# A change to a kernel

A Trainium2 kernel in raw Bass. Each change is traced through the code before it is run; then its result is given, and at the end why.

## The inputs

From the reference program:

~~~python
kernel_name = 'mk_macaron_d1_jaxref_r8_9ac9f4'
~~~

The reference program's inputs, by name, type and shape:

~~~text
L0_attn_hidden_states: float32 [4, 256, 512]
L0_attn_in_proj_w: float32 [18560, 512]
L0_attn_conv_w: float32 [10240, 1, 4]
L0_attn_conv_b: float32 [10240]
L0_attn_dt_bias: float32 [128]
L0_attn_D: float32 [128]
L0_attn_norm_w: float32 [8192]
L0_attn_out_proj_w: float32 [512, 8192]
L0_ffn_base_W: float32 [512, 512]
L0_ffn_router_W: float32 [8, 512]
L0_ffn_lora_A: float32 [8, 512, 16]
L0_ffn_lora_B: float32 [8, 16, 512]
~~~

## The kernel

This version passes the check below. Parts that the changes do not touch are left out, as marked.

~~~python
from contextlib import ExitStack
import concourse.bass as bass
from concourse import mybir
F32 = mybir.dt.float32
F32R = mybir.dt.float32r
ALU = mybir.AluOpType
ACT = mybir.ActivationFunctionType
AX = mybir.AxisListType
P = 128
BATCH, SEQ, HID = 4, 256, 512
TOK = BATCH * SEQ
TT = TOK // P
KT = HID // P
NH, HD = 128, 64
NG = 8
GH = NH // NG
CH = P
TAPS = 4
INTER = NH * HD
XT = INTER // NG // P
WPG = 2 + 2 * XT
HALF = 512
HB = HALF // SEQ
STEPS = 2 * XT
UNITS = 4 + STEPS
OUTS = 16
SUMS = STEPS - 2
QUAD = XT // 2
PAIR = SEQ + CH
NE, RANK = 8, 16
LORA = NE * RANK
LN_EPS = 1e-5
RMS_EPS = 1e-5
# ... lines 34 to 37 left out
def place_constants(nc, ctx, m):
    def sb(name, shape, dt=F32):
        return ctx.enter_context(nc.sbuf_tensor(name, shape, dt))
    m.ident = sb("ident", [P, P])
    m.ones = sb("ones", [P, 1])
    m.res = sb("res", [P, TT, HID])
# ... lines 44 to 51 stand in the diff
    m.mv = sb("mv", [P, TT, 2])
    m.bank = [ctx.enter_context(nc.psum_tensor(f"bank{i}", [P, HALF], F32)) for i in range(8)]
class LayerNorm:
    NAMES = ["stats", "mv", "eps", "sqrt", "rstd", "nmr", "xn", "xt", "hhi", "hlo"]
# ... lines 56 to 62 left out
    def variances(self, dve, i):
        nc, m, s = self.nc, self.m, self.s
        first, end = self.batches[i]
# ... lines 66 to 71 left out
    def root(self, act, i):
        act.wait_ge(self.s["eps"], i + 1)
        r = self.rstd[:, slice(*self.batches[i])]
        self.nc.scalar.activation(r, r, ACT.Sqrt).then_inc(self.s["sqrt"], 1)
    def scales(self, dve, i):
        nc, s = self.nc, self.s
        at = slice(*self.batches[i])
# ... lines 79 to 83 left out
    def normalise(self, act, t):
        batch = [first <= t < end for first, end in self.batches].index(True)
        act.wait_ge(self.s["nmr"], batch + 1)
        if t >= 4:
            act.wait_ge(self.s["xt"], t - 3)
        self.nc.scalar.activation(self.xn[:, t % 4, :], self.m.res[:, t, :], ACT.Identity,
                                  scale=self.rstd[:, t:t + 1], bias=self.nmr[:, t:t + 1]).then_inc(self.s["xn"], 1)
    def transpose(self, pe, t):
# ... lines 92 to 94 left out
        for k in range(KT):
            last = self.nc.tensor.transpose(self.m.bank[t % 2][:, k * P:(k + 1) * P],
# ... lines 97 to 109 left out
def three_pass(nc, out, w_hi, w_lo, x_hi, x_lo, first, last):
    nc.tensor.matmul(out, w_hi, x_hi, start=first, stop=False)
    nc.tensor.matmul(out, w_hi, x_lo, start=False, stop=False)
    return nc.tensor.matmul(out, w_lo, x_hi, start=False, stop=last)
def semaphores(nc, ctx, prefix, names):
    return {n: ctx.enter_context(nc.semaphore(f"{prefix}_{n}")) for n in names}
def ffn_phase(nc, m, tag, x_dram, out_dram, base_wt, router_wt, lora_a, lora_b, dt_of=None, ln=None):
    with ExitStack() as ctx:
        def sb(name, shape, dt=F32):
            return ctx.enter_context(nc.sbuf_tensor(f"{tag}_{name}", shape, dt))
# ... lines 120 to 147 left out
        MID_BANK, LT_BANK, WT_BANK = m.bank[2], m.bank[3], m.bank[5]
# ... lines 149 to 409 left out
        def _(pe):
# ... lines 411 to 437 left out
            def transpose_weights(h):
# ... lines 439 to 441 left out
                for t in range(4):
                    last = nc.tensor.transpose(WT_BANK[:, t * P:(t + 1) * P], wide[:, h, t, :], m.ident[:, :])
                last.then_inc(s["wt"], 1)
            def base(t):
# ... lines 446 to 454 left out
                at = slice(t * P, (t + 1) * P)
# ... lines 456 to 458 left out
            def lora_b_products(t):
                h, at = t // 4, slice(t % 4 * P, (t % 4 + 1) * P)
# ... lines 461 to 512 left out
class DtPart:
    def __init__(self, nc, ctx, m, tag, xn, w_dt, dt_bias, ncs_dram, ip):
        def sb(name, shape, dt=F32):
            return ctx.enter_context(nc.sbuf_tensor(f"dt_{name}", shape, dt))
        self.nc, self.m, self.w_dt, self.dt_bias, self.ncs_dram, self.ip = nc, m, w_dt, dt_bias, ncs_dram, ip
# ... lines 518 to 557 left out
    def project(self, pe, h):
        nc, m, s = self.nc, self.m, self.s
        pe.wait_ge(s["w_lo"], 1)
        pe.wait_ge(self.ln.s["hlo"], 4 * h + 4)
        at = slice(h * HALF, (h + 1) * HALF)
        for k in range(KT):
            last = three_pass(nc, m.bank[3 - h][:, :], self.w_hi[:, k, :], self.w_lo[:, k, :],
                              m.h_hi[:, k, at], m.h_lo[:, k, at], k == 0, k == KT - 1)
        last.then_inc(s["dt"], 1)
# ... lines 567 to 589 left out
    def sums_on_dve(self, dve, h):
# ... lines 591 to 599 left out
        for t in range(4):
            at = slice(t * CH, (t + 1) * CH)
# ... lines 602 to 604 left out
        for t in range(4):
            at = slice(t * CH, (t + 1) * CH)
# ... lines 607 to 611 left out
    def transpose_rows(self, pe, h):
        nc, m, s = self.nc, self.m, self.s
        pe.wait_ge(s["cs"], 4 * h + 4)
        for src, bank in ((self.ncs, 4), (self.dt, 6)):
            for t in range(4):
                last = nc.tensor.transpose(m.bank[bank + h][:, t * NH:(t + 1) * NH],
# ... lines 618 to 621 left out
        for i, (dst, bank) in enumerate(((m.ncs, 4), (m.dtt, 6))):
# ... lines 623 to 626 left out
def first(g):
    return isinstance(g, int) and g == 0
# ... lines 629 to 631 left out
    st = u - 4
    return 2 + 2 * (st // 2), st % 2, 2 + st // 2
def w_freed(eng, s, g, w):
# ... lines 635 to 639 left out
    elif p == -2:
        eng.wait_ge(s["proj"], 1 + UNITS * g)
    elif p == -1:
        eng.wait_ge(s["gate"], 1 + STEPS * g)
    elif p < 2:
        eng.wait_ge(s["proj"], 1 + UNITS * g + p + 3)
    elif p % 2 == 0:
        eng.wait_ge(s["proj"], 1 + UNITS * g + 4 + p)
    else:
        eng.wait_ge(s["gate"], 1 + STEPS * g + p - 1)
# ... lines 650 to 655 stand in the diff
            return ctx.enter_context(nc.sbuf_tensor(f"mx_{name}", shape, dt))
        self.nc, self.m, self.w_in, self.conv_w, self.conv_b, self.d_skip = nc, m, w_in, conv_w, conv_b, d_skip
        self.s = semaphores(nc, ctx, "mx", [
            "const_in", "nw_in", "const", "proj", "gate", "xt", "y", "cb", "out", "ss",
            "evac", "th", "tg", "decay", "sq", "yhi", "whi", "wohi", "gcopy", "root",
            "tap", "conv", "mix", "xd", "sg", "ysb", "cbt", "gsum", "outsb", "ms", "inv", "wolo",
# ... lines 662 to 670 left out
        self.cb = sb("cb", [P, 2 + XT])
# ... lines 672 to 685 left out
    def round_w(self, act, g, w):
        act.wait_ge(self.raw_in[w % 3], 16 * (WPG // 3 * g + w // 3 + 1))
        w_freed(act, self.s, g, w)
        self.nc.scalar.activation(self.w_hi[:, w % 3, :, :], self.w_raw[:, w % 3, :, :],
                                  ACT.Copy).then_inc(self.s["whi"], 1)
# ... lines 691 to 694 left out
    def project(self, pe, g, u):
        nc, m, s = self.nc, self.m, self.s
        w, hf, _ = unit_of(u)
        pe.wait_ge(s["wlo"], 1 + WPG * g + w + 1)
        if not (first(g) and u < 2):
            pe.wait_ge(s["tap"], 1 + (TAPS - 1) * (UNITS * g + u - 1))
        at = slice(hf * HALF, (hf + 1) * HALF)
        for k in range(KT):
            last = three_pass(nc, m.bank[u % 2][:, :], self.w_hi[:, w % 3, k, :], self.w_lo[:, w % 3, k, :],
                              m.h_hi[:, k, at], m.h_lo[:, k, at], k == 0, k == KT - 1)
        last.then_inc(s["proj"], 1)
# ... lines 706 to 713 left out
    def evacuate(self, act, g, u):
        s = self.s
        _, _, c = unit_of(u)
        act.wait_ge(s["proj"], 1 + UNITS * g + u + 1)
        if u < 4:
            if not first(g):
                act.wait_ge(s["ysb"], 1 + STEPS * g + u - 3)
        elif u < 8:
            act.wait_ge(s["cb"], 1 + 2 * g + (u - 4) // 2 + 1)
        else:
            act.wait_ge(s["ysb"], 1 + STEPS * g + u - 7)
        self.nc.scalar.activation(self.acc[:, u % 4, :, :],
                                  self.m.bank[u % 2][:, :].rearrange("p (b t) -> p b t", b=HB),
                                  ACT.Identity, bias=self.cb[:, c:c + 1],
                                  scale=self.cw[:, c, TAPS - 1:TAPS]).then_inc(s["evac"], 1)
    def tap(self, dve, g, u, k):
        s = self.s
        _, _, c = unit_of(u)
        if k == 1:
            dve.wait_ge(s["evac"], 1 + UNITS * g + u + 1)
        else:
            dve.wait_ge(s["tap"], 1 + (TAPS - 1) * (UNITS * g + u) + k - 1)
        src = self.m.bank[u % 2][:, :].rearrange("p (b t) -> p b t", b=HB)
        dst = self.acc[:, u % 4, :, k:SEQ]
        self.nc.vector.scalar_tensor_tensor(dst, src[:, :, 0:SEQ - k], self.cw[:, c, TAPS - 1 - k:TAPS - k], dst,
                                            ALU.mult, ALU.add).then_inc(s["tap"], 1)
    def taps(self, dve, g, u):
        for k in range(1, TAPS):
            self.tap(dve, g, u, k)
def mixer_phase(nc, m, ip, norm_w, w_out, ncs_dram, next_ln):
    with ExitStack() as ctx:
        def sb(name, shape, dt=F32):
            return ctx.enter_context(nc.sbuf_tensor(f"mx_{name}", shape, dt))
        s, acc, d_raw, w_hi, w_lo = ip.s, ip.acc, ip.d_raw, ip.w_hi, ip.w_lo
# ... lines 748 to 755 stand in the diff
        gncs = sb("gncs", [P, TT, GH])
        csb = sb("csb", [P, 2, 2, HALF])
        th = sb("th", [P, 2, HALF])
        xd = sb("xd", [P, 2, HB * 2, 2, HD])
# ... lines 760 to 772 stand in the diff
        def loop_groups(eng, group):
# ... lines 774 to 779 stand in the diff
            def load_wo(g, j):
                sp.wait_ge(s["wolo"], 1 + XT * g + max(j - 1, 0))
                sp.dma_start(wo_raw[:, j % 2, :], w_out[g, j, :, :]).then_inc(wo_in[j % 2], 16)
            def load_cs(g, st):
                step_slot_freed(sp, s["decay"], g, st)
                src = ncs_dram[g, st // 2, :, st % 2, :].partition_broadcast(P)
                sp.dma_start(csb[:, st % 2, :, :], src).then_inc(cs_in[st % 2], 16)
            def load_norm_w(g):
                sp.wait_ge(s["wolo"], 1 + XT * g)
                sp.dma_start(nw[:, :], norm_w[g, :, :]).then_inc(s["nw_in"], 16)
# ... lines 790 to 797 left out
            def group(g, more):
                for st in range(STEPS):
# ... lines 800 to 807 left out
                    if st % 2 == 1 and (st + 1) // 2 < XT:
# ... lines 809 to 811 left out
                if more:
                    load_late(g + 1)
# ... lines 814 to 820 stand in the diff
                rows = csb[:, i, :, :].rearrange("p h (b l) -> p (h b) l", b=HB)
                nc.gpsimd.affine_select(out=rows[:, :, 0:CH], in_=rows[:, :, 0:CH], compare_op=ALU.is_ge, fill=MASKED,
                                        base=0, pattern=[[0, 2 * HB], [1, CH]],
                                        channel_multiplier=-1).then_inc(s["masked0"], 1)
                step_slot_freed(pool, s["y"], g, st)
                nc.gpsimd.affine_select(out=mix[:, i, :, :, :].rearrange("p h b l -> p (h b) l")[:, :, SEQ:PAIR],
                                        in_=rows[:, :, CH:SEQ], compare_op=ALU.is_ge, fill=MASKED,
                                        base=0, pattern=[[0, 2 * HB], [1, CH]],
                                        channel_multiplier=-1).then_inc(s["masked1"], 1)
# ... lines 830 to 842 stand in the diff
                pool.wait_ge(s["sq"], 1 + STEPS * g + st + 1)
                if st >= 4:
                    pool.wait_ge(s["ssum"], 1 + SUMS * g + st - 3)
                nc.gpsimd.tensor_tensor(ssum[:, i, :], ssum[:, i, :], sq[:, i, :], ALU.add).then_inc(s["ssum"], 1)
            mask_diagonals(0, 0)
            ip.remainder_w(pool, 0, 3)
            def group(g, more):
                for st in range(STEPS + 1):
                    if st + 1 < STEPS:
                        mask_diagonals(g, st + 1)
                    elif st + 1 == STEPS and more:
                        mask_diagonals(g + 1, 0)
                    if st >= 1:
                        gate_y(g, st - 1)
                    if st + 4 < WPG:
# ... lines 858 to 881 stand in the diff
            def tanh_conv(g, u):
                act.wait_ge(s["tap"], 1 + (TAPS - 1) * (UNITS * g + u + 1))
                act.wait_ge(s["conv"], 1 + UNITS * g + max(u - 1, 0))
                nc.scalar.activation(th[:, u % 2, :], acc[:, u % 4, :, :].rearrange("p b t -> p (b t)"),
                                     ACT.Tanh).then_inc(s["th"], 1)
            def decay_from_first(g, st):
                i, j, hf = st % 2, st // 2, st % 2
                act.wait_ge(s["masked0"], 1 + STEPS * g + st + 1)
# ... lines 890 to 895 left out
            def decay_from_second(g, st):
                i, j, hf = st % 2, st // 2, st % 2
                act.wait_ge(s["masked1"], 1 + STEPS * g + st + 1)
                for b in range(HB):
                    for hd in range(2):
                        tile, head = 2 * (HB * hf + b) + 1, 2 * j + hd
                        last = nc.scalar.activation(mix[:, i, hd, b, SEQ:PAIR], mix[:, i, hd, b, SEQ:PAIR], ACT.Exp,
                                                    bias=gncs[:, tile, head:head + 1], scale=-1.0)
                last.then_inc(s["decay"], 1)
            def tanh_gate(g, st):
# ... lines 906 to 933 stand in the diff
            evacuate(0, 2)
            decay_from_first(0, 0)
            evacuate(0, 3)
            tanh_conv(0, 2)
            decay_from_second(0, 0)
            ip.round_w(act, 0, 3)
# ... lines 940 to 947 stand in the diff
                    if not here and more:
                        act.wait_ge(s["const"], 1 + 5 * (g + 1) + 3)
                    if here or more:
                        decay_from_first(gn, stn)
                    if st + 4 < WPG:
# ... lines 953 to 1009 stand in the diff
                dve.wait_ge(s["th"], 1 + UNITS * g + u + 1)
                a = acc[:, u % 4, :, :].rearrange("p b t -> p (b t)")
                nc.vector.scalar_tensor_tensor(a, th[:, u % 2, :], 1.0, a, ALU.add, ALU.mult).then_inc(s["conv"], 1)
            def keep_bc(g, hf):
                dve.wait_ge(s["cb"], 1 + 2 * g + hf + 1)
                dve.wait_ge(s["mix"], 1 + STEPS * g)
                banks = Y_BANK if hf == 0 else O_BANK
                for b in range(HB):
                    last = nc.vector.tensor_copy(cbt[:, hf, b, :], banks[b][:, 0:PAIR])
                last.then_inc(s["cbt"], 1)
            def make_mix(g, st):
                i, hf = st % 2, st % 2
# ... lines 1022 to 1026 left out
                nc.vector.tensor_tensor(a, a, both, ALU.mult).then_inc(s["mix"], 1)
            def scale_x(g, st):
                i, j, hf = st % 2, st // 2, st % 2
                dve.wait_ge(s["xt"], 1 + STEPS * g + st + 1)
                dve.wait_ge(s["y"], 1 + STEPS * g + max(st - 1, 0))
                nc.vector.tensor_tensor(
                    xd[:, i, :, :, :], T_BANK[:, :].rearrange("p (t h c) -> p t h c", h=2, c=HD),
                    gdt[:, 4 * hf:4 * hf + 4, 2 * j:2 * j + 2].unsqueeze(3).to_broadcast([P, 4, 2, HD]),
                    ALU.mult).then_inc(s["xd"], 1)
# ... lines 1036 to 1045 stand in the diff
                a = sg[:, st % 2, :]
# ... lines 1047 to 1072 stand in the diff
                nc.vector.tensor_copy(gncs[:, :, :], m.ncs[:, :, bass.ds(g * GH, GH)]).then_inc(s["const"], 1)
            def head_constants(g):
                dve.wait_ge(s["xd"], 1 + STEPS * g)
                dve.wait_ge(s["ysb"], 1 + STEPS * g)
                nc.vector.tensor_scalar(dh[:, :], d_raw[:, :], 0.5, None, ALU.mult).then_inc(s["const"], 1)
                nc.vector.tensor_scalar(gdt[:, :, :], m.dtt[:, :, bass.ds(g * GH, GH)], 0.5, None,
                                        ALU.mult).then_inc(s["const"], 1)
# ... lines 1080 to 1082 left out
            silu_conv(0, 0)
            silu_conv(0, 1)
            taps(0, 2)
            taps(0, 3)
            silu_conv(0, 2)
# ... lines 1088 to 1187 stand in the diff
                    nc.tensor.matmul(banks[b][:, 0:SEQ], bb[:, 0:CH], cc, start=True, stop=True)
                    last = nc.tensor.matmul(banks[b][:, SEQ:PAIR], bb[:, CH:SEQ], cc[:, CH:SEQ],
                                            start=True, stop=True)
                last.then_inc(s["cb"], 1)
# ... lines 1192 to 1198 stand in the diff
                                               acc[:, st % 4, t // 2, t % 2 * CH:(t % 2 + 1) * CH], m.ident[:, :])
                last.then_inc(s["xt"], 1)
            def project_gate(g, st):
                w, hf = 3 + 2 * (st // 2), st % 2
                pe.wait_ge(s["wlo"], 1 + WPG * g + w + 1)
                pe.wait_ge(s["sg"], 1 + STEPS * g + st)
                at = slice(hf * HALF, (hf + 1) * HALF)
                for k in range(KT):
                    last = three_pass(nc, G_BANK[:, :], w_hi[:, w % 3, k, :], w_lo[:, w % 3, k, :],
                                      m.h_hi[:, k, at], m.h_lo[:, k, at], k == 0, k == KT - 1)
                last.then_inc(s["gate"], 1)
            def mix_tokens(g, st):
# ... lines 1211 to 1215 left out
                else:
                    pe.wait_ge(s["ysb"], 1 + STEPS * g + st - 1)
                for b in range(HB):
                    c0 = b * SEQ
                    for hd in range(2):
                        rows = slice(hd * HD, (hd + 1) * HD)
                        nc.tensor.matmul(Y_BANK[i][rows, c0:c0 + SEQ], xd[:, i, 2 * b, hd, :],
                                         mix[:, i, hd, b, 0:SEQ], start=True, stop=False)
                    for hd in range(2):
                        rows = slice(hd * HD, (hd + 1) * HD)
# ... lines 1226 to 1247 stand in the diff
                for t in range(4):
                    last = nc.tensor.matmul(T_BANK[:, 4 * hf + t:4 * hf + t + 1], ssum[:, hf, t * P:(t + 1) * P],
                                            m.ones[:, :], start=True, stop=True)
                last.then_inc(s["ss"], 1)
# ... lines 1252 to 1291 stand in the diff
    with ExitStack() as ctx:
        place_constants(nc, ctx, m)
        ip = InProj(nc, ctx, m, w_in, conv_w, conv_b, d_skip)
# ... lines 1295 to 1299 left out
def kernel(**inputs):
# ... lines 1301 to 1304 left out
    tiles = a["attn_in_proj_w"].reshape(-1, P, KT, P).transpose(0, 3, 2, 1)
# ... lines 1306 to 1311 left out
    arrays = {
# ... lines 1313 to 1319 left out
        "norm_w": a["attn_norm_w"].reshape(NG, XT, P).transpose(0, 2, 1),
        "w_out": a["attn_out_proj_w"].T.reshape(NG, XT, P, HID),
        "base_wt": a["ffn_base_W"].T.reshape(KT, P, HID).transpose(1, 0, 2).reshape(P, KT * HID),
        "router_wt": a["ffn_router_W"].T.reshape(KT, P, NE).transpose(1, 0, 2),
        "lora_a": a["ffn_lora_A"].transpose(1, 0, 2).reshape(KT, P, LORA).transpose(1, 0, 2),
# ... lines 1325 to 1331 stand in the diff
    out = nc.dram_tensor("out", (TOK, HID), F32, kind="ExternalOutput").ap()
    program(nc, ncs_dram=ncs_dram, out=out, **aps)
    r = run_bass_kernel_spmd(nc, [{f"in_{k}": v for k, v in arrays.items()}], core_ids=[0])
    return r.results[0]["out"].reshape(BATCH, SEQ, HID)
~~~

## The check

Each version is built for the chip and then run in the instruction-level simulator with its race detector on. The run must end, and the outputs must be finite and agree with the reference within bounds. A version can fail by a data race, a semaphore race, a deadlock, NaN or inf, wrong values, a read of memory that it has not written, or a refusal by the build. The simulator fills memory that was never written with NaN and refuses most reads of bytes that still belong to an earlier tile.

## Change 1, to the kernel above

~~~diff
--- before.py
+++ after.py
@@ -44,8 +44,6 @@
     m.gacc = sb("gacc", [P, TT, HID])
     m.h_hi = sb("h_hi", [P, KT, TOK], F32R)
     m.h_lo = sb("h_lo", [P, KT, TOK], F32R)
-    m.yg_hi = sb("yg_hi", [P, QUAD, 2, HALF], F32R)
-    m.yg_lo = sb("yg_lo", [P, QUAD, 2, HALF], F32R)
     m.ncs = sb("ncs", [P, TT, NH])
     m.dtt = sb("dtt", [P, TT, NH])
     m.stat = sb("stat", [P, TT, 6])
@@ -650,6 +648,9 @@
 def start_at_one(eng, sems):
     for sem in sems:
         eng.sem_inc(sem, 1)
+def start_after_quad(eng, sems):
+    for sem in sems:
+        eng.sem_inc(sem, 1 + XT)
 class InProj:
     def __init__(self, nc, ctx, m, w_in, conv_w, conv_b, d_skip):
         def sb(name, shape, dt=F32):
@@ -748,8 +749,10 @@
         wo_in = [ctx.enter_context(nc.semaphore(f"mx_wo_in{i}")) for i in range(2)]
         cs_in = [ctx.enter_context(nc.semaphore(f"mx_cs_in{i}")) for i in range(2)]
         wo_raw = sb("wo_raw", [P, 2, HID])
-        wo_hi = sb("wo_hi", [P, QUAD, HID], F32R)
-        wo_lo = sb("wo_lo", [P, QUAD, HID], F32R)
+        wo_hi = sb("wo_hi", [P, XT, HID], F32R)
+        wo_lo = sb("wo_lo", [P, XT, HID], F32R)
+        yt_hi = sb("yt_hi", [P, 2, QUAD, P], F32R)
+        yt_lo = sb("yt_lo", [P, 2, QUAD, P], F32R)
         nw = sb("nw", [P, XT])
         dh = sb("dh", [P, XT])
         gdt = sb("gdt", [P, TT, GH])
@@ -760,13 +763,16 @@
         mix = sb("mix", [P, 2, 2, HB, PAIR])
         cbt = sb("cbt", [P, 2, HB, PAIR])
         sg = sb("sg", [P, 2, HALF])
-        y = sb("y", [P, 2, HALF])
+        y = sb("y", [P, STEPS, HALF])
         sq = sb("sq", [P, 2, HALF])
         ssum = sb("ssum", [P, 2, HALF])
-        rms = sb("rms", [P, 2, 4])
+        rms = sb("rms", [P, TT])
         B_UNIT, C_UNIT = 0, 1
         next_ln.xn = csb[:, :, :, :].rearrange("p i h n -> p (i h) n")
         G_BANK, T_BANK, Y_BANK, O_BANK = m.bank[2], m.bank[3], m.bank[4:6], m.bank[6:8]
+        def y_tile(q, hf, t):
+            rows = y[:, XT * q:XT * (q + 1), :].rearrange("p (r h) n -> p r h n", h=2)
+            return rows[:, :, hf, t * P:(t + 1) * P]
         def step_slot_freed(eng, sem, g, st):
             if not (first(g) and st == 0):
                 eng.wait_ge(sem, 1 + STEPS * g + st - 1)
@@ -774,6 +780,19 @@
             with eng.Fori(0, NG - 1) as g:
                 group(g, True)
             group(NG - 1, False)
+        def loop_halves(eng, steps, tail):
+            steps(0, range(XT), True)
+            with eng.Fori(0, NG - 1) as g:
+                steps(g, range(XT, STEPS), True)
+                tail(g, True)
+                steps(g + 1, range(XT), True)
+            steps(NG - 1, range(XT, STEPS), False)
+            tail(NG - 1, False)
+        def tile_of_step(p):
+            q = 1 if p < XT else 0
+            return q, p % XT // 4, p % 4
+        def has_tile(g, p):
+            return p >= XT or not first(g)
         block = ctx.enter_context(nc.Block())
         @block.sync
         def _(sp):
@@ -814,7 +833,8 @@
             loop_groups(sp, group)
         @block.gpsimd
         def _(pool):
-            start_at_one(pool, [s["yg"], s["ylo"], s["ssum"], s["masked0"], s["masked1"]])
+            start_at_one(pool, [s["yg"], s["ssum"], s["masked0"], s["masked1"]])
+            start_after_quad(pool, [s["ylo"]])
             def mask_diagonals(g, st):
                 i = st % 2
                 pool.wait_ge(cs_in[i], 16 * (STEPS // 2 * g + st // 2 + 1))
@@ -830,13 +850,11 @@
             def gate_y(g, st):
                 pool.wait_ge(s["ysb"], 1 + STEPS * g + st + 1)
                 pool.wait_ge(s["sg"], 1 + STEPS * g + st + 1)
-                i = st % 2
-                nc.gpsimd.tensor_tensor(y[:, i, :], y[:, i, :], sg[:, i, :], ALU.mult).then_inc(s["yg"], 1)
-            def split_y(g, st):
-                i = st % 2
-                pool.wait_ge(s["yhi"], 1 + STEPS * g + st + 1)
-                nc.gpsimd.tensor_tensor(m.yg_lo[:, st // 2 % QUAD, i, :], y[:, i, :],
-                                        m.yg_hi[:, st // 2 % QUAD, i, :].bitcast(F32),
+                nc.gpsimd.tensor_tensor(y[:, st, :], y[:, st, :], sg[:, st % 2, :], ALU.mult).then_inc(s["yg"], 1)
+            def split_tile(g, p):
+                q, hf, t = tile_of_step(p)
+                pool.wait_ge(s["yhi"], 1 + STEPS * g + p + 1)
+                nc.gpsimd.tensor_tensor(yt_lo[:, p % 2, :, :], y_tile(q, hf, t), yt_hi[:, p % 2, :, :].bitcast(F32),
                                         ALU.subtract).then_inc(s["ylo"], 1)
             def sum_squares(g, st):
                 i = st % 2
@@ -858,24 +876,29 @@
                         ip.remainder_w(pool, g, st + 4)
                     elif more:
                         ip.remainder_w(pool, g + 1, st + 4 - WPG)
-                    if st >= 1:
-                        split_y(g, st - 1)
+                    if st + 1 < STEPS:
+                        if has_tile(g, st + 1):
+                            split_tile(g, st + 1)
+                    elif st == STEPS:
+                        split_tile(g + 1, 0)
                     if st >= 3:
                         sum_squares(g, st - 1)
                 if more:
                     ip.remainder_w(pool, g + 1, 3)
             for g in range(NG):
                 group(g, g + 1 < NG)
+            for p in range(1, XT):
+                split_tile(NG, p)
         @block.scalar
         def _(act):
-            start_at_one(act, [s["th"], s["tg"], s["decay"], s["sq"], s["yhi"], s["wohi"],
-                               s["gcopy"], s["root"]])
+            start_at_one(act, [s["th"], s["tg"], s["decay"], s["sq"], s["wohi"], s["gcopy"], s["root"]])
+            start_after_quad(act, [s["yhi"]])
             def split_wo(g, j):
                 act.wait_ge(wo_in[j % 2], 16 * (XT // 2 * g + j // 2 + 1))
                 if j == 0:
                     act.wait_ge(s["nw_in"], 16 * g + 16)
-                act.wait_ge(s["out"], 1 + OUTS * g + (8 if j >= QUAD else 0))
-                nc.scalar.activation(wo_hi[:, j % QUAD, :], wo_raw[:, j % 2, :], ACT.Copy,
+                act.wait_ge(s["out"], 1 + STEPS * g + (XT if j >= QUAD else 0))
+                nc.scalar.activation(wo_hi[:, j, :], wo_raw[:, j % 2, :], ACT.Copy,
                                      scale=nw[:, j:j + 1]).then_inc(s["wohi"], 1)
             def evacuate(g, u):
                 ip.evacuate(act, g, u)
@@ -906,28 +929,28 @@
                 act.wait_ge(s["gate"], 1 + STEPS * g + st + 1)
                 act.wait_ge(s["yg"], 1 + STEPS * g + max(st - 1, 0))
                 nc.scalar.activation(sg[:, st % 2, :], G_BANK[:, :], ACT.Tanh, scale=0.5).then_inc(s["tg"], 1)
-            def round_y(g, st):
-                q, i = st // 8, st % 2
-                act.wait_ge(s["yg"], 1 + STEPS * g + st + 1)
-                act.wait_ge(s["out"], 1 + OUTS * g + (4 * (i + 1) if q else 0))
-                nc.scalar.activation(m.yg_hi[:, st // 2 % QUAD, i, :], y[:, i, :], ACT.Copy).then_inc(s["yhi"], 1)
+            def round_tile(g, p):
+                q, hf, t = tile_of_step(p)
+                act.wait_ge(s["yg"], 1 + STEPS * g + (XT - 1 + hf if q == 0 else hf - 1))
+                act.wait_ge(s["out"], 1 + STEPS * g + p - 1)
+                nc.scalar.activation(yt_hi[:, p % 2, :, :], y_tile(q, hf, t), ACT.Copy).then_inc(s["yhi"], 1)
             def square(g, st):
                 i = st % 2
+                act.wait_ge(s["yg"], 1 + STEPS * g + st + 1)
                 if st < 2:
                     act.wait_ge(s["ss"], 1 + 2 * g)
                 else:
                     act.wait_ge(s["ssum"], 1 + SUMS * g + max(st - 3, 0))
-                nc.scalar.activation(ssum[:, i, :] if st < 2 else sq[:, i, :], y[:, i, :],
+                nc.scalar.activation(ssum[:, i, :] if st < 2 else sq[:, i, :], y[:, st, :],
                                      ACT.Square).then_inc(s["sq"], 1)
-            def keep_quad(g, hf, tiles):
-                for t in tiles:
-                    n = 4 * hf + t
-                    act.wait_ge(s["out"], 1 + OUTS * g + n + 1)
-                    act.wait_ge(s["outsb"], 1 + 8 * g)
-                    nc.scalar.activation(m.gacc[:, n, :], O_BANK[n % 2][:, :], ACT.Copy).then_inc(s["gcopy"], 1)
-            def root(g, hf):
-                act.wait_ge(s["ms"], 1 + 2 * g + hf + 1)
-                nc.scalar.activation(rms[:, hf, :], rms[:, hf, :], ACT.Sqrt).then_inc(s["root"], 1)
+            def keep_first_quad(g, p):
+                n = p - XT
+                act.wait_ge(s["out"], 1 + STEPS * g + p + 1)
+                act.wait_ge(s["outsb"], 1 + TT * g + n + 1)
+                nc.scalar.activation(m.gacc[:, n, :], O_BANK[p % 2][:, :], ACT.Copy).then_inc(s["gcopy"], 1)
+            def root(g):
+                act.wait_ge(s["ms"], 1 + g + 1)
+                nc.scalar.activation(rms[:, :], rms[:, :], ACT.Sqrt).then_inc(s["root"], 1)
             act.wait_ge(s["const"], 1 + 3)
             tanh_conv(0, 0)
             tanh_conv(0, 1)
@@ -940,8 +963,8 @@
             tanh_conv(0, 3)
             evacuate(0, 4)
             tanh_conv(0, 4)
-            def group(g, more):
-                for st in range(STEPS):
+            def steps(g, these, more):
+                for st in these:
                     here = st + 1 < STEPS
                     if here or more:
                         gn, stn, un = (g, st + 1, st + 5) if here else (g + 1, 0, 0)
@@ -953,57 +976,59 @@
                         ip.round_w(act, g, st + 4)
                     elif more:
                         ip.round_w(act, g + 1, st + 4 - WPG)
+                    if st > XT:
+                        keep_first_quad(g, st - 1)
+                    if here or more:
+                        evacuate(gn, un)
                     if st >= 1:
-                        round_y(g, st - 1)
-                    if st in (8, 9):
                         square(g, st - 1)
-                        keep_quad(g, st - 8, range(2))
-                        decay_from_second(g, st + 1)
-                        keep_quad(g, st - 8, range(2, 4))
-                        evacuate(g, st + 5)
-                    else:
-                        if here or more:
-                            evacuate(gn, un)
-                        if st >= 1:
-                            square(g, st - 1)
-                        if here or more:
-                            decay_from_second(gn, stn)
-                    if st in (0, 2, 4, 6):
-                        split_wo(g, st // 2)
-                    if st in (9, 11, 13, 15):
-                        split_wo(g, (st - 1) // 2)
+                    if here and has_tile(g, st + 1):
+                        round_tile(g, st + 1)
+                    if here or more:
+                        decay_from_second(gn, stn)
                     tanh_gate(g, st)
                     if here or more:
                         tanh_conv(gn, un)
-                round_y(g, STEPS - 1)
-                square(g, STEPS - 1)
+                    if st % 2 == 0:
+                        split_wo(g, st // 2)
+            def tail(g, more):
+                keep_first_quad(g, STEPS - 1)
+                round_tile(g + 1, 0)
                 if more:
                     evacuate(g + 1, 1)
+                    square(g, STEPS - 1)
                     ip.round_w(act, g + 1, 2)
-                root(g, 0)
-                if more:
                     tanh_conv(g + 1, 1)
                     evacuate(g + 1, 2)
                     tanh_conv(g + 1, 2)
                     evacuate(g + 1, 3)
-                root(g, 1)
-                if not more:
+                    tanh_conv(g + 1, 3)
+                    ip.round_w(act, g + 1, 3)
+                    evacuate(g + 1, 4)
+                    tanh_conv(g + 1, 4)
+                    root(g)
+                else:
+                    square(g, STEPS - 1)
+                    round_tile(NG, 1)
+                    root(g)
+                    for p in range(2, 6):
+                        round_tile(NG, p)
                     next_ln.root(act, 0)
-                    for t in range(4):
-                        next_ln.normalise(act, t)
+                    next_ln.normalise(act, 0)
+                    next_ln.normalise(act, 1)
+                    round_tile(NG, 6)
+                    next_ln.normalise(act, 2)
+                    next_ln.normalise(act, 3)
+                    round_tile(NG, 7)
                     for t in range(4):
                         next_ln.round(act, t)
                     next_ln.root(act, 1)
-                if more:
-                    ip.round_w(act, g + 1, 3)
-                    tanh_conv(g + 1, 3)
-                    evacuate(g + 1, 4)
-                    tanh_conv(g + 1, 4)
-            loop_groups(act, group)
+            loop_halves(act, steps, tail)
         @block.vector
         def _(dve):
-            start_at_one(dve, [s["conv"], s["mix"], s["xd"], s["sg"], s["ysb"], s["cbt"], s["gsum"],
-                               s["outsb"], s["ms"], s["inv"], s["wolo"]])
+            start_at_one(dve, [s["conv"], s["mix"], s["xd"], s["sg"], s["ysb"], s["cbt"],
+                               s["ms"], s["inv"], s["wolo"]])
+            start_after_quad(dve, [s["gsum"], s["outsb"]])
             def taps(g, u):
                 ip.taps(dve, g, u)
             def silu_conv(g, u):
@@ -1036,10 +1061,9 @@
             def skip_y(g, st):
                 i, j = st % 2, st // 2
                 dve.wait_ge(s["y"], 1 + STEPS * g + st + 1)
-                dve.wait_ge(s["sq"], 1 + STEPS * g + max(st - 1, 0))
-                dve.wait_ge(s["ylo"], 1 + STEPS * g + max(st - 1, 0))
+                dve.wait_ge(s["ylo"], 1 + STEPS * g + (XT if st >= XT else 0))
                 x = acc[:, st % 4, :, :].rearrange("p b t -> p (b t)")
-                nc.vector.scalar_tensor_tensor(y[:, i, :], x, dh[:, j:j + 1], Y_BANK[i][:, :],
+                nc.vector.scalar_tensor_tensor(y[:, st, :], x, dh[:, j:j + 1], Y_BANK[i][:, :],
                                                ALU.mult, ALU.add).then_inc(s["ysb"], 1)
             def silu_gate(g, st):
                 dve.wait_ge(s["tg"], 1 + STEPS * g + st + 1)
@@ -1047,26 +1071,26 @@
                 nc.vector.scalar_tensor_tensor(a, a, 1.0, G_BANK[:, :], ALU.add, ALU.mult).then_inc(s["sg"], 1)
             def split_wo(g, j):
                 dve.wait_ge(s["wohi"], 1 + XT * g + j + 1)
-                nc.vector.scalar_tensor_tensor(wo_lo[:, j % QUAD, :], wo_raw[:, j % 2, :], nw[:, j:j + 1],
-                                               wo_hi[:, j % QUAD, :].bitcast(F32),
+                nc.vector.scalar_tensor_tensor(wo_lo[:, j, :], wo_raw[:, j % 2, :], nw[:, j:j + 1],
+                                               wo_hi[:, j, :].bitcast(F32),
                                                ALU.mult, ALU.subtract).then_inc(s["wolo"], 1)
-            def mean_square(g, hf):
-                dve.wait_ge(s["ss"], 1 + 2 * g + hf + 1)
-                dve.wait_ge(s["outsb"], 1 + 8 * g)
-                nc.vector.tensor_scalar(rms[:, hf, :], T_BANK[:, 4 * hf:4 * hf + 4], 1.0 / (XT * P), RMS_EPS,
+            def mean_square(g):
+                dve.wait_ge(s["ss"], 1 + 2 * g + 2)
+                dve.wait_ge(s["outsb"], 1 + TT * g + TT)
+                nc.vector.tensor_scalar(rms[:, :], T_BANK[:, 0:TT], 1.0 / (XT * P), RMS_EPS,
                                         ALU.mult, ALU.add).then_inc(s["ms"], 1)
-            def inverse(g, hf):
-                dve.wait_ge(s["root"], 1 + 2 * g + hf + 1)
-                nc.vector.reciprocal(rms[:, hf, :], rms[:, hf, :]).then_inc(s["inv"], 1)
-                dve.wait_ge(s["inv"], 1 + 2 * g + hf + 1)
+            def inverse(g):
+                dve.wait_ge(s["root"], 1 + g + 1)
+                nc.vector.reciprocal(rms[:, :], rms[:, :]).then_inc(s["inv"], 1)
             def add_quads(g, n):
-                dve.wait_ge(s["gcopy"], 1 + 8 * g + 8)
-                dve.wait_ge(s["out"], 1 + OUTS * g + 8 + n + 1)
+                dve.wait_ge(s["gcopy"], 1 + TT * (g - 1) + n + 1)
+                dve.wait_ge(s["out"], 1 + STEPS * g + n + 1)
                 nc.vector.tensor_tensor(m.gacc[:, n, :], O_BANK[n % 2][:, :], m.gacc[:, n, :],
                                         ALU.add).then_inc(s["gsum"], 1)
             def add_group(g, n):
-                dve.wait_ge(s["gsum"], 1 + 8 * g + n + 1)
-                nc.vector.scalar_tensor_tensor(m.res[:, n, :], m.gacc[:, n, :], rms[:, n // 4, n % 4:n % 4 + 1],
+                dve.wait_ge(s["inv"], 1 + g)
+                dve.wait_ge(s["gsum"], 1 + TT * g + n + 1)
+                nc.vector.scalar_tensor_tensor(m.res[:, n, :], m.gacc[:, n, :], rms[:, n:n + 1],
                                                m.res[:, n, :], ALU.mult, ALU.add).then_inc(s["outsb"], 1)
             def decay_constants(g):
                 dve.wait_ge(s["decay"], 1 + STEPS * g)
@@ -1088,100 +1112,86 @@
             silu_conv(0, 3)
             keep_bc(0, 0)
             taps(0, 4)
-            def group(g, more):
-                for st in range(STEPS):
+            keep_bc(0, 1)
+            def steps(g, these, more):
+                for st in these:
                     if st >= 1:
                         skip_y(g, st - 1)
                     silu_conv(g, st + 4)
-                    if st == 1:
-                        keep_bc(g, 1)
                     make_mix(g, st)
                     scale_x(g, st)
                     here = st + 1 < STEPS
                     gn, un = (g, st + 5) if here else (g + 1, 0)
                     if here or more:
-                        ip.tap(dve, gn, un, 1)
-                    if here or more:
-                        ip.tap(dve, gn, un, 2)
-                    if st in (2, 4, 6):
-                        split_wo(g, st // 2 - 1)
-                    elif st == 7:
-                        split_wo(g, 3)
-                    elif st in (11, 13, 15):
-                        split_wo(g, (st - 3) // 2)
-                    if here or more:
-                        ip.tap(dve, gn, un, 3)
+                        ip.taps(dve, gn, un)
                     silu_gate(g, st)
+                    if st % 2 == 1:
+                        split_wo(g, st // 2)
+                    if 1 <= st <= XT and has_tile(g, st - 1):
+                        add_quads(g, st - 1)
+                        add_group(g, st - 1)
                     if st == STEPS - 2 and more:
                         ip.conv_constants(dve, g + 1)
                         decay_constants(g + 1)
-                split_wo(g, 7)
+            def tail(g, more):
                 skip_y(g, STEPS - 1)
                 if more:
                     silu_conv(g + 1, 0)
                     head_constants(g + 1)
-                mean_square(g, 0)
-                if more:
                     taps(g + 1, 1)
-                add_quads(g, 0)
-                if more:
                     silu_conv(g + 1, 1)
-                add_quads(g, 1)
-                inverse(g, 0)
-                add_group(g, 0)
-                add_group(g, 1)
-                add_quads(g, 2)
-                add_group(g, 2)
-                add_quads(g, 3)
-                add_group(g, 3)
-                if more:
                     taps(g + 1, 2)
+                    silu_conv(g + 1, 2)
+                    taps(g + 1, 3)
                     keep_bc(g + 1, 0)
-                    silu_conv(g + 1, 2)
-                mean_square(g, 1)
-                if not more:
+                    mean_square(g)
+                    silu_conv(g + 1, 3)
+                    taps(g + 1, 4)
+                    keep_bc(g + 1, 1)
+                    inverse(g)
+                else:
+                    add_quads(NG, 0)
+                    add_quads(NG, 1)
+                    mean_square(g)
+                    inverse(g)
+                    add_group(NG, 0)
+                    add_group(NG, 1)
+                    for n in (2, 3):
+                        add_quads(NG, n)
+                        add_group(NG, n)
                     for n in range(4):
-                        dve.wait_ge(s["outsb"], 1 + 8 * g + n + 1)
+                        dve.wait_ge(s["outsb"], 1 + TT * NG + n + 1)
                         next_ln.statistics(n)
                     next_ln.variances(dve, 0)
-                if more:
-                    taps(g + 1, 3)
-                add_quads(g, 4)
-                if more:
-                    silu_conv(g + 1, 3)
-                else:
+                    add_quads(NG, 4)
                     next_ln.scales(dve, 0)
-                add_quads(g, 5)
-                inverse(g, 1)
-                add_group(g, 4)
-                add_group(g, 5)
-                if not more:
+                    add_quads(NG, 5)
+                    add_group(NG, 4)
+                    add_group(NG, 5)
                     for n in (4, 5):
-                        dve.wait_ge(s["outsb"], 1 + 8 * g + n + 1)
+                        dve.wait_ge(s["outsb"], 1 + TT * NG + n + 1)
                         next_ln.statistics(n)
                         next_ln.remainder(dve, n - 4)
-                if more:
-                    taps(g + 1, 4)
-                add_quads(g, 6)
-                add_group(g, 6)
-                if not more:
-                    dve.wait_ge(s["outsb"], 1 + 8 * g + 7)
+                    add_quads(NG, 6)
+                    add_group(NG, 6)
+                    dve.wait_ge(s["outsb"], 1 + TT * NG + 7)
                     next_ln.statistics(6)
                     next_ln.variances(dve, 1)
                     next_ln.remainder(dve, 2)
                     next_ln.remainder(dve, 3)
-                add_quads(g, 7)
-                add_group(g, 7)
-            loop_groups(dve, group)
+                    add_quads(NG, 7)
+                    add_group(NG, 7)
+            loop_halves(dve, steps, tail)
         @block.tensor
         def _(pe):
-            start_at_one(pe, [s["gate"], s["xt"], s["y"], s["cb"], s["out"], s["ss"]])
+            start_at_one(pe, [s["gate"], s["xt"], s["y"], s["cb"], s["ss"]])
+            start_after_quad(pe, [s["out"]])
             def b_dot_c(g, hf):
                 pe.wait_ge(s["conv"], 1 + UNITS * g + 2 * hf + 2)
                 if hf == 0:
                     pe.wait_ge(s["ysb"], 1 + STEPS * g)
                 else:
-                    pe.wait_ge(s["outsb"], 1 + 8 * g)
+                    pe.wait_ge(s["gcopy"], 1 + TT * g)
                 banks = Y_BANK if hf == 0 else O_BANK
                 for b in range(HB):
                     bb, cc = acc[:, 2 * hf + B_UNIT, b, :], acc[:, 2 * hf + C_UNIT, b, :]
@@ -1192,7 +1202,7 @@
             def transpose_x(g, st):
                 pe.wait_ge(s["conv"], 1 + UNITS * g + st + 5)
                 if st == 0:
-                    pe.wait_ge(s["ms"], 1 + 2 * g)
+                    pe.wait_ge(s["ms"], 1 + g)
                 pe.wait_ge(s["xd"], 1 + STEPS * g + st)
                 for t in range(2 * HB):
                     last = nc.tensor.transpose(T_BANK[:, t * P:(t + 1) * P],
@@ -1226,22 +1236,23 @@
                         last = nc.tensor.matmul(Y_BANK[i][rows, c0 + CH:c0 + SEQ], xd[:, i, 2 * b + 1, hd, :],
                                                 mix[:, i, hd, b, SEQ:PAIR], start=False, stop=True)
                 last.then_inc(s["y"], 1)
-            def project_out(g, q, hf, tiles=range(4)):
-                pe.wait_ge(s["ylo"], 1 + STEPS * g + 8 * q + 7 + hf)
-                pe.wait_ge(s["wolo"], 1 + XT * g + QUAD * (q + 1))
-                for t in tiles:
-                    n = 8 * q + 4 * hf + t
-                    if n < 2:
-                        pe.wait_ge(s["cbt"], 1 + 2 * g + 2)
-                    elif n < 10:
-                        pe.wait_ge(s["gcopy"], 1 + 8 * g + n - 1)
-                    else:
-                        pe.wait_ge(s["gsum"], 1 + 8 * g + n - 9)
-                    for r in range(QUAD):
-                        at = slice(t * P, (t + 1) * P)
-                        last = three_pass(nc, O_BANK[n % 2][:, :], m.yg_hi[:, r, hf, at], m.yg_lo[:, r, hf, at],
-                                          wo_hi[:, r, :], wo_lo[:, r, :], r == 0, r == QUAD - 1)
-                    last.then_inc(s["out"], 1)
+            def project_out(g, p):
+                q = tile_of_step(p)[0]
+                i, bank = p % 2, O_BANK[p % 2]
+                pe.wait_ge(s["ylo"], 1 + STEPS * g + p + 1)
+                pe.wait_ge(s["wolo"], 1 + XT * g + (QUAD if q == 0 else 0))
+                if p > XT + 1:
+                    pe.wait_ge(s["gcopy"], 1 + TT * g + p - XT - 1)
+                elif p >= 2:
+                    pe.wait_ge(s["gsum"], 1 + TT * g + p - 1)
+                elif isinstance(g, int) and g == NG:
+                    pe.wait_ge(s["gcopy"], 1 + TT * g - 1 + p)
+                else:
+                    pe.wait_ge(s["cbt"], 1 + 2 * g + 2)
+                for r in range(QUAD):
+                    last = three_pass(nc, bank[:, :], yt_hi[:, i, r, :], yt_lo[:, i, r, :],
+                                      wo_hi[:, QUAD * q + r, :], wo_lo[:, QUAD * q + r, :], r == 0, r == QUAD - 1)
+                last.then_inc(s["out"], 1)
             def sum_over_channels(g, hf):
                 pe.wait_ge(s["ssum"], 1 + SUMS * g + SUMS - 1 + hf)
                 pe.wait_ge(s["xd"], 1 + STEPS * g + STEPS)
@@ -1252,40 +1263,42 @@
             ip.project(pe, 0, 3)
             b_dot_c(0, 0)
             ip.project(pe, 0, 4)
-            def group(g, more):
-                for st in range(STEPS):
+            b_dot_c(0, 1)
+            def steps(g, these, more):
+                for st in these:
                     if st + 1 < STEPS:
                         ip.project(pe, g, st + 5)
                     elif more:
                         ip.project(pe, g + 1, 0)
                     transpose_x(g, st)
-                    if st == 0:
-                        b_dot_c(g, 1)
                     project_gate(g, st)
+                    if has_tile(g, st):
+                        project_out(g, st)
                     mix_tokens(g, st)
-                    if st in (7, 8):
-                        project_out(g, 0, st - 7)
+            def tail(g, more):
                 if more:
                     ip.project(pe, g + 1, 1)
-                sum_over_channels(g, 0)
-                project_out(g, 1, 0)
-                if more:
+                    sum_over_channels(g, 0)
                     ip.project(pe, g + 1, 2)
+                    ip.project(pe, g + 1, 3)
                     b_dot_c(g + 1, 0)
-                    ip.project(pe, g + 1, 3)
-                sum_over_channels(g, 1)
-                project_out(g, 1, 1, range(2))
-                if more:
+                    sum_over_channels(g, 1)
                     ip.project(pe, g + 1, 4)
-                    project_out(g, 1, 1, range(2, 4))
+                    b_dot_c(g + 1, 1)
                 else:
+                    project_out(NG, 0)
+                    sum_over_channels(g, 0)
+                    project_out(NG, 1)
+                    sum_over_channels(g, 1)
+                    for p in range(2, 6):
+                        project_out(NG, p)
                     for t in (0, 1):
                         next_ln.transpose(pe, t)
-                    project_out(g, 1, 1, range(2, 3))
+                    project_out(NG, 6)
                     for t in (2, 3):
                         next_ln.transpose(pe, t)
-                    project_out(g, 1, 1, range(3, 4))
-            loop_groups(pe, group)
+                    project_out(NG, 7)
+            loop_halves(pe, steps, tail)
 def program(nc, x, w_in, w_dt, conv_w, conv_b, dt_bias, d_skip, norm_w, w_out, base_wt, router_wt, lora_a, lora_b,
             ncs_dram, out):
     m = Chip()
@@ -1325,7 +1338,7 @@
         "lora_b": a["ffn_lora_B"].reshape(LORA, HID),
     }
     arrays = {k: np.ascontiguousarray(v) for k, v in arrays.items()}
-    nc = bacc.Bacc("TRN2", target_bir_lowering=False, num_devices=1)
+    nc = bacc.Bacc("TRN2", target_bir_lowering=False, num_devices=1, dynamic_dma_scratch_size=1024)
     aps = {k: nc.dram_tensor(f"in_{k}", v.shape, mybir.dt.from_np(v.dtype), kind="ExternalInput").ap()
            for k, v in arrays.items()}
     ncs_dram = nc.dram_tensor("cs_rows", (NG, XT, 2, 2, HALF), F32, kind="Internal").ap()
~~~

### Trace

1. The diff, in order.
- Chip: drops `yg_hi`, `yg_lo` (16384 bytes each).
- `start_after_quad`: starts a semaphore at 1+XT = 9.
- Mixer buffers: `wo_hi`/`wo_lo` hold 8 blocks, `yt_hi`/`yt_lo` are new with two slots, `y` holds 16 rows, `rms` is [P,8].
- `y_tile`, `loop_halves`, `tile_of_step`, `has_tile` are new.
- Pool: `gate_y` by row, `split_tile`; `ylo` starts at 9.
- Act: `round_tile`, `keep_first_quad`, one `root`; `yhi` starts at 9; `split_wo` bounds change.
- DVE: one `mean_square`/`inverse`; `add_quads`/`add_group` move into steps 1..8; `gsum`, `outsb` start at 9; `keep_bc(.,1)` is earlier.
- PE: `project_out(g, p)`, one tile per step; `out` starts at 9; `b_dot_c(.,1)` is earlier and waits on `gcopy`.
- Builder: `dynamic_dma_scratch_size=1024`.

2. Constants: XT=8, STEPS=16, QUAD=4, UNITS=20, WPG=18, GH=16. p=0..7 is the previous group's second quad (q=1), p=8..15 this group's first (q=0). Group 0 lacks p=0..7, so after its p=8 `out`, `ylo` and `yhi` stand at 10 = 1+0+8+1. The base of 9 agrees. `gsum`/`outsb` skip eight in group 0 and also start at 9. `gcopy` is produced in every group and starts at 1. These counts agree.

3. Shapes. `y_tile` takes 8 rows as (r h), picks hf and 128 columns: [P,4,128], equal to `yt_hi[:, p % 2, :, :]`. Each stationary slice is [P,128]; the moving `wo_hi` slice is 512 wide, one bank. Pool touches only SBUF here. The F32R results in `yt` still come from ACT Copy and a tensor_tensor subtract.

4. Does space hold? Chip: ident 512, ones 4, four 16384 buffers, ncs and dtt 8192, stat 192, mv 64 = 74500. Mixer: wo_raw 4096, wo pair 32768, yt pair 8192, nw and dh 64, gdt and gncs 1024, csb 8192, th 4096, xd 4096, mix 12288, cbt 6144, sg 4096, y 32768, sq and ssum 8192, rms 32 = 126048. InProj declarations are mostly left out; its uses imply three weight buffers of 6144 and acc of 8192, 26624, plus `cb` 40 and a few hundred for constants. The sum is near 227600. The Trainium skill's SBUF page gives 224 KiB active per partition with 16 KiB of descriptor scratch taken off; if the option's 1024 is bytes per partition, 229376-1024 = 228352 remains. About 700 bytes are left, less unseen small tensors. It appears to fit but is not proved.

5. Rows of `y`. `round_tile` for q=0, hf=0 reads rows 0,2,4,6 and waits `yg` at +7, gate_y(6); hf=1 waits +8. For q=1 the bound +hf-1 is row 14+hf of the previous group. Overwrite: `skip_y(g,0..7)` waits `ylo` at 1+16g, tile 15 of g-1; rows 8..15 wait +8, tile 7 of g. Does the removed `sq` wait expose `square`? Row 15's square comes in the tail before round_tile(g+1,1), and the `ylo` +8 wait follows round_tile(g+1,7). Rows 0..7 are squared by step 8, before round_tile(15) at step 14. ScalarE is strict FIFO in the skill, and the chain runs act, pool, DVE.

6. Slots of `yt`. `round_tile(g,p)` waits `out` at 1+16g+p-1, which is project_out(p-2). That product itself waited `ylo`, so the split of p-2 is over too. The first trip, p=8 of group 0, needs 8 and finds 9. `split_tile` waits this p's `yhi`.

7. `wo` blocks. Blocks 0..3 serve p=8..15: `split_wo(g,j<4)` waits `out` 1+16g. Blocks 4..7 serve p=0..7 of g+1: the wait inside `split_wo(g+1,j)` is +8. PE waits `wolo` +4 for q=0 and 1+8g for q=1. DVE splits j at step 2j+1 and act rounds it at 2j. The raw loads' order on SP is left out; `load_wo` waits `wolo`, and each split now comes no later than before (j=4: step 9 against 11).

8. O_BANK. p=2..9 waits `gsum` 1+8g+p-1, add_quads(p-2), same bank. p=10 waits `gcopy` 1+8g+1, the copy of tile 8. p=0,1 wait `cbt`. Is p=8 of group 0 loose, with `gsum` already 9 while keep_bc(0,1) reads the bank? PE also needs `wolo` at 1+4, from DVE step 7, after the preamble's `keep_bc(0, 1)`. Closed. `b_dot_c(g,1)` waits `gcopy` 1+8g, tile 15's copy; the earlier tiles are behind it. At g=8, p=0 asks 64 (tile 14's copy) and p=1 asks 65: exact.

9. `gacc` and `rms`. keep_first_quad(g,8+n) waits `outsb` 1+8g+n+1, the release by add_group(g,n). add_quads(g,n) waits `gcopy` 1+8(g-1)+n+1. mean_square(g) waits `outsb` 1+8g+8 and `ss` 1+2g+2, root waits `ms`, inverse waits `root`, add_group(g+1) waits `inv` 1+g+1. T_BANK is reused at the next step 0 after `ms` 1+g+1. Both halves of the sums are consumed before that.

10. Middle trip, st=9. PE: project 14, transpose, gate, project_out(9), which needs `ylo` of 9 from pool step 8. Pool step 8 masks step 9 (needs `y` of 7), gates 7, then splits 9 after act step 8 rounds it. Act step 8 before that needs `proj` of unit 13 (PE step 8) and `yg` of 7. `gsum` for p=9 is add_quads(7), DVE step 8, whose taps need evac 13. No edge leads forward. Act step 9 keeps tile 8 from PE step 8. Step 15 has no round of p=16; the tail's `round_tile(g + 1, 0)` supplies it and pool's st==16 branch takes it.

11. Tail of a middle group. Could pool at st=16 block act? Pool wants gate 15, then weight 2, which act rounds after square(15). Square needs `yg` of 15, before the weight on pool, and `ssum` of 13, from st=14. evacuate(g+1,1) needs PE's project 1, whose weight was split at pool st=15. Later sum_squares(15) feeds PE sum 1. DVE then needs cb for hf=0, issued before that sum. Evac 4 needs project 4, after the sum; it needs taps through unit 2. keep_bc(1) needs silu_conv(3), hence tanh 3, issued before act's evac 4. Root comes after tanh 4, and inverse after taps 4. There is no cycle.

12. Last tail. PE: p=0, sum 0, p=1, sum 1, p=2..5. DVE takes quads 0 and 1, then mean_square; act has rounded p=0,1 before root. Tile p=4 needs add_quads(2), after inverse, and root precedes the rounds of 2..5. Transposes 0,1 need normalise 0,1, after scales(0), which follows add_quads(4), fed by p=4. round_tile 6 needs `out` of 4; p=6 needs add_quads(4). remainder(0) waits on act's rounds, after tile 7's round, which needs only `out` of 5. p=7 needs add_quads(5). It runs to the end.

13. `loop_halves` calls steps for 0, then g 8..15, tail, g+1 0..7, seven times, then group 7's end: every half once. `has_tile` with a register g is true, right for g+1≥1, and skips only group 0's p<8, where the literal 0 is passed.

14. The riskiest new accesses are O_BANK at p=8 in group 0, closed by `pe.wait_ge(s["wolo"], ...)`, and whole `y` reuse, closed by the new `ylo` wait in `skip_y`. What remains is the narrow SBUF margin and left-out users of the removed buffers. The build would meet those first, but no printed line shows either failing. A pass is expected.

Verdict before the run: it passes the check (chance of passing: 82 in 100).

### Result

The version failed with a data race.

~~~text
RaceCondition: Single-core race (core 0)
READ(gacc) without proper synchronization with prior op WRITE(gacc) which is DVE instruction #262, but this READ is only synchronized with DVE instructions through #259.
Prior Instruction I-5423 : DVE TensorTensor wait:S[mx_out]>=R[DVE_tmp_5375] out=[dt.float32@gacc_set+3584:[[4096, 128], [1, 512]]] in=[dt.float32@bank7_set:[[512, 128], [1, 512]], dt.float32@gacc_set+3584:[[4096, 128], [1, 512]]] op=AluOpType.add  update:S[mx_gsum]++1
Current Instruction I-5432 : DVE TensorScalarPtr wait:S[mx_gsum]>=R[DVE_tmp_5429] out=[dt.float32@res_set+3584:[[4096, 128], [1, 512]]] in=[dt.float32@gacc_set+3584:[[4096, 128], [1, 512]], dt.float32@mx_rms_set+7:[[8, 128], [1, 1]], dt.float32@res_set+3584:[[4096, 128], [1, 512]]] op0=AluOpType.mult reverse0=False op1=AluOpType.add reverse1=False apply_transpose=False is_tensor_scalar_addr=False is_scalar_tensor_tensor=True is_tensor_tensor_scan=False negate_second_output=False  update:S[mx_outsb]++1
Prior Instruction Traceback:
  File 
~~~

## Trying a fix

The message pairs `add_quads` (the prior TensorTensor) with `add_group` (the current TensorScalarPtr), both at `gacc` offset 3584 = 7 * 512, so n=7. `loop_halves` peels only group 0's steps 0..7. The second half starts at st=8 with a register g, including 0, and there DVE's `1 <= st <= XT` names tile st-1=7. `first(g)` is false for a register, so `has_tile` admits the absent tile. With g=0 its bounds are `gcopy` 1, `out` 9 and `gsum` 9, all met by starting values. `add_group` therefore does not await the sum, hence #259 against #262; the extra tile would also shift `gsum` and `outsb` by one. One repair is to keep tiles 0..7 inside the peeled half. Adding tile st at step st does this; other engines already split at p=8.

~~~diff
--- before.py
+++ after.py
@@ -1128,7 +1128,7 @@
                     if st % 2 == 1:
                         split_wo(g, st // 2)
-                    if 1 <= st <= XT and has_tile(g, st - 1):
-                        add_quads(g, st - 1)
-                        add_group(g, st - 1)
+                    if st < XT and has_tile(g, st):
+                        add_quads(g, st)
+                        add_group(g, st)
                     if st == STEPS - 2 and more:
                         ip.conv_constants(dve, g + 1)
~~~

Group 0 now adds no old tile; each later group adds exactly eight, so `gsum` reaches 1+8g+n+1 only after its own add. The new risk is a cycle, because DVE waits for `project_out(g, st)` one step sooner. For st=7 that product needs pool's split at st=6, `add_quads` of 5 and DVE's `scale_x` of 6, all earlier. No space changes. A second hidden race, or a left-out wait, is the remaining risk. Chance of passing: 83 in 100.

The patched version passed the check.

The adds in `steps` of tiles p = 0..7, the previous group's second quad, now all stand in the half `range(XT)`, which for group 0 is called with the literal 0, so group 0 emits no add for an absent tile. The pass bears this out; the patched version was not run on a chip. It cures the fault. It gives up one step of slack: DVE's `add_quads(g, st)` now waits for `project_out(g, st)` in the same step. The order is tighter than the fault needed, but the run shows no cycle. No other printed guard needs mending.

## Why change 1 failed

The deciding rule comes from the message: a DVE read needs synchronization even after a DVE write. The Trainium skill's VectorE page agrees. A wait supplies that order only if its count lies above every value the semaphore can hold before the write has completed.

Before the change each group added all eight of its own tiles, with `gsum` starting at 1, so `1 + 8 * g + n + 1` was reached only by that tile's own sum. A chip would be harmed even with perfect ordering: a nonexistent contribution, scaled by `rms` before any printed write of it, enters `res` tile 7 (not run).

The trace in hindsight. Step 13 is wrong: "skips only group 0's p<8, where the literal 0 is passed". It assumed p = `st` or `st + 1` at every call, while DVE alone asked about `st - 1`. PE's `has_tile(g, st)` at 8 and act's `has_tile(g, st + 1)` at 7 both give p = 8, so those calls were sound.

Step 2's "`gsum`/`outsb` skip eight in group 0" is false of the failing version. They skip seven, and both counts run one too high afterwards, so step 9's exact `outsb` waits are one short from then on. Step 8's claim that the `gsum` wait for p=2..9 means add_quads(p-2) fails likewise from group 1 on, where add_quads(p-3) already meets it (for p=2, the count left by the group before), and steps 10 and 12 lean on the same count. The patched version makes these counts true. Step 10 traced st = 9 with general values and passed over step 8 at g = 0. Step 14's list of what remains leaves out this add, which the printed lines show. Its space worry did not materialise: the build succeeded in both the failing and the patched version.

To carry over. When a loop is split between literal and register trips, evaluate each guard that tests for a literal index at the split point, including guards offset by one step, with the register holding its first value. Where a semaphore's start value stands for skipped work, check that this work is really not emitted, since its waits would already be met.
